# Causal mask, score scaling and row maximum of the attention softmax: moved from TensorE, VectorE and ScalarE into one VectorE pass over the score banks

A Trainium2 kernel in raw Bass, reviewed for correctness before it was run.

## The reference

~~~python
import numpy as np
import jax
import jax.numpy as jnp
def _softmax(x, axis=-1):
    return jax.nn.softmax(x, axis=axis)
def _gelu(x):
    return jax.nn.gelu(x, approximate=True)
def _silu(x):
    return jax.nn.silu(x)
def _sigmoid(x):
    return jax.nn.sigmoid(x)
def _layernorm(x, axis=-1, eps=1e-05):
    m = jnp.mean(x, axis=axis, keepdims=True)
    v = jnp.var(x, axis=axis, keepdims=True)
    return (x - m) / jnp.sqrt(v + eps)
def _scatter_add(tgt, idx, src, axis=0):
    return tgt.at[idx].add(src)
def _segment_sum(src, seg, n):
    return jax.ops.segment_sum(src, seg, n)
kernel_name = 'mk_macaron_d1_jaxref_r8_3975e0'
def setup_inputs(seed: int=0):
    np.random.seed(seed)
    _w = jnp.asarray
    def _L0_attn_setup():
        import jax, jax.numpy as jnp
        import numpy as np
        HEADS = 16
        KV_HEADS = 4
        DIM_HEAD = 128
        DIM = 256
        ROPE_BASE = 10000.0
        def rotate_half(t):
            t1, t2 = jnp.split(t, 2, axis=-1)
            return jnp.concatenate((-t2, t1), axis=-1)
        def apply_rotary(t, cos, sin):
            return t * cos + rotate_half(t) * sin
        key = jax.random.key(seed)
        ks = jax.random.split(key, 6)
        b, n = (4, 128)
        s = 1.0 / np.sqrt(DIM)
        x = jax.random.normal(ks[0], (b, n, DIM), dtype=jnp.float32)
        Wq = jax.random.normal(ks[1], (DIM, HEADS * DIM_HEAD), dtype=jnp.float32) * s
        Wk = jax.random.normal(ks[2], (DIM, KV_HEADS * DIM_HEAD), dtype=jnp.float32) * s
        Wv = jax.random.normal(ks[3], (DIM, KV_HEADS * DIM_HEAD), dtype=jnp.float32) * s
        Wo = jax.random.normal(ks[4], (HEADS * DIM_HEAD, DIM), dtype=jnp.float32) * s
        head_scale = 1.0 + 0.02 * jax.random.normal(ks[5], (1, HEADS, 1, 1), dtype=jnp.float32)
        return {'x': x, 'Wq': Wq, 'Wk': Wk, 'Wv': Wv, 'Wo': Wo, 'head_scale': head_scale}
    _L0_attn_in = _L0_attn_setup()
    def _L0_ffn_setup():
        import jax, jax.numpy as jnp
        import numpy as np
        D_MODEL = 256
        D_EXPERT = 1024
        EPS = 1e-08
        def ternary_quant(w):
            scale = jnp.mean(jnp.abs(w)) + EPS
            q = jnp.clip(jnp.round(w / scale), -1.0, 1.0) * scale
            return w + jax.lax.stop_gradient(q - w)
        key = jax.random.key(seed)
        k_x, k_up, k_gate, k_down = jax.random.split(key, 4)
        std_in = 1.0 / np.sqrt(D_MODEL)
        std_exp = 1.0 / np.sqrt(D_EXPERT)
        return {'x': jax.random.normal(k_x, (4, 256, D_MODEL), dtype=jnp.float32), 'W_up': jax.random.normal(k_up, (D_EXPERT, D_MODEL), dtype=jnp.float32) * std_in, 'W_gate': jax.random.normal(k_gate, (D_EXPERT, D_MODEL), dtype=jnp.float32) * std_in, 'W_down': jax.random.normal(k_down, (D_MODEL, D_EXPERT), dtype=jnp.float32) * std_exp}
    _L0_ffn_in = _L0_ffn_setup()
    _d = {'L0_attn_x': _L0_attn_in['x'], 'L0_attn_Wq': _L0_attn_in['Wq'], 'L0_attn_Wk': _L0_attn_in['Wk'], 'L0_attn_Wv': _L0_attn_in['Wv'], 'L0_attn_Wo': _L0_attn_in['Wo'], 'L0_attn_head_scale': _L0_attn_in['head_scale'], 'L0_ffn_W_up': _L0_ffn_in['W_up'], 'L0_ffn_W_gate': _L0_ffn_in['W_gate'], 'L0_ffn_W_down': _L0_ffn_in['W_down']}
    _x0 = _d['L0_attn_x']
    _d['L0_attn_x'] = jax.random.normal(jax.random.fold_in(jax.random.key(seed), 1), (16, 256, 256), dtype=_x0.dtype)
    del _x0
    return _d
def reference(L0_attn_x, L0_attn_Wq, L0_attn_Wk, L0_attn_Wv, L0_attn_Wo, L0_attn_head_scale, L0_ffn_W_up, L0_ffn_W_gate, L0_ffn_W_down):
    def _L0_attn_ref(x, Wq, Wk, Wv, Wo, head_scale):
        import jax, jax.numpy as jnp
        import numpy as np
        HEADS = 16
        KV_HEADS = 4
        DIM_HEAD = 128
        DIM = 256
        ROPE_BASE = 10000.0
        def rotate_half(t):
            t1, t2 = jnp.split(t, 2, axis=-1)
            return jnp.concatenate((-t2, t1), axis=-1)
        def apply_rotary(t, cos, sin):
            return t * cos + rotate_half(t) * sin
        b, n, _ = x.shape
        q = (x @ Wq).reshape(b, n, HEADS, DIM_HEAD).transpose(0, 2, 1, 3)
        k = (x @ Wk).reshape(b, n, KV_HEADS, DIM_HEAD).transpose(0, 2, 1, 3)
        v = (x @ Wv).reshape(b, n, KV_HEADS, DIM_HEAD).transpose(0, 2, 1, 3)
        inv_freq = 1.0 / ROPE_BASE ** (jnp.arange(0, DIM_HEAD, 2, dtype=jnp.float32) / DIM_HEAD)
        freqs = jnp.arange(n, dtype=jnp.float32)[:, None] * inv_freq[None, :]
        emb = jnp.concatenate((freqs, freqs), axis=-1)
        cos, sin = (jnp.cos(emb), jnp.sin(emb))
        q = apply_rotary(q, cos, sin)
        k = apply_rotary(k, cos, sin)
        rep = HEADS // KV_HEADS
        k = jnp.repeat(k, rep, axis=1)
        v = jnp.repeat(v, rep, axis=1)
        scale = 1.0 / jnp.sqrt(jnp.array(DIM_HEAD, dtype=x.dtype))
        scores = jnp.einsum('bhid,bhjd->bhij', q, k) * scale
        causal = jnp.tril(jnp.ones((n, n), dtype=bool))
        scores = jnp.where(causal, scores, jnp.finfo(scores.dtype).min)
        attn = jax.nn.softmax(scores, axis=-1)
        out = jnp.einsum('bhij,bhjd->bhid', attn, v)
        out = out * head_scale
        out = out.transpose(0, 2, 1, 3).reshape(b, n, HEADS * DIM_HEAD)
        return out @ Wo
    def _L0_ffn_ref(x, W_up, W_gate, W_down):
        import jax, jax.numpy as jnp
        import numpy as np
        D_MODEL = 256
        D_EXPERT = 1024
        EPS = 1e-08
        def ternary_quant(w):
            scale = jnp.mean(jnp.abs(w)) + EPS
            q = jnp.clip(jnp.round(w / scale), -1.0, 1.0) * scale
            return w + jax.lax.stop_gradient(q - w)
        wu = ternary_quant(W_up)
        wg = ternary_quant(W_gate)
        wd = ternary_quant(W_down)
        up = jnp.einsum('bsd,ed->bse', x, wu)
        gate = jnp.einsum('bsd,ed->bse', x, wg)
        hidden = jax.nn.silu(up) * gate
        return jnp.einsum('bse,de->bsd', hidden, wd)
    x = L0_attn_x
    x = x + 0.5 * _L0_ffn_ref(_layernorm(x, axis=-1), L0_ffn_W_up, L0_ffn_W_gate, L0_ffn_W_down)
    x = x + _L0_attn_ref(_layernorm(x, axis=-1), L0_attn_Wq, L0_attn_Wk, L0_attn_Wv, L0_attn_Wo, L0_attn_head_scale)
    x = x + 0.5 * _L0_ffn_ref(_layernorm(x, axis=-1), L0_ffn_W_up, L0_ffn_W_gate, L0_ffn_W_down)
    return x
_drawn_inputs = setup_inputs
def setup_inputs(seed=0):
    import zlib
    import numpy as np
    out = dict(_drawn_inputs(seed))
    spreads = {}
    factors = {}
    for name, (base, spread) in spreads.items():
        noise = np.random.default_rng([zlib.crc32(name.encode()), seed]).standard_normal(out[name].shape)
        drawn = base * np.exp(spread * noise) if base else spread * noise
        out[name] = jnp.asarray(drawn.astype(out[name].dtype))
    for name, factor in factors.items():
        out[name] = (out[name] * factor).astype(out[name].dtype)
    return out
~~~

## The kernel before

This version passed the check below.

Parts that the change does not touch are left out, as marked.

~~~python
from contextlib import ExitStack
import numpy as np
import concourse.bass as bass
from concourse import mybir
F32 = mybir.dt.float32
F16 = mybir.dt.float16
BF16 = mybir.dt.bfloat16
ALU = mybir.AluOpType
ACT = mybir.ActivationFunctionType
AX = mybir.AxisListType
BATCH, SEQ, D = 16, 256, 256
HEADS, KV, DH = 16, 4, 128
E = 1024
TOK = BATCH * SEQ
P = 128
DC = D // P
FC = E // P
TILE = 512
TILES = TOK // TILE
SUB = TILE // P
PAIRS = HEADS // 2
UNITS = 2 * BATCH
STEPS = BATCH * PAIRS
EPS = 1e-5
LNS = 16.0
WTOP = 1024.0
QS = 2.0 ** -7
VS = 2.0 ** -8
PS = 2.0 ** 12
HSC = 2.0 ** -5
MASKED = -1e36
def program(nc, x, wq, wk, wv, wo, hscale, wu, wg, wd, cos_t, sin_t, out):
    ctx = ExitStack()
    with ctx:
        def sb(name, shape, dt):
            return ctx.enter_context(nc.sbuf_tensor(name, shape, dt))
        def pb(name):
            return ctx.enter_context(nc.psum_tensor(name, [P, 512], F32))
        def sem(name):
            return ctx.enter_context(nc.semaphore(name))
        X = sb("X", [P, TOK // P * D], F32)
        XH = sb("XH", [P, DC, TOK], F16)
        XL = sb("XL", [P, DC, TOK], F16)
        TU = sb("TU", [P, DC, E], F16)
        TG = sb("TG", [P, DC, E], F16)
        TD = sb("TD", [P, FC, D], F16)
        WQH, WQL = (sb(n, [P, DC, HEADS * DH], F16) for n in ("WQH", "WQL"))
        WKH, WKL = (sb(n, [P, DC, KV * DH], F16) for n in ("WKH", "WKL"))
        WVH, WVL = (sb(n, [P, DC, KV * DH], F16) for n in ("WVH", "WVL"))
        WOH, WOL = (sb(n, [P, HEADS, D], F16) for n in ("WOH", "WOL"))
        ARENA = sb("ARENA", [P, 8192], F32)
        RQ, RO = ARENA[:, 0:4096], ARENA[:, 4096:8192]
        OH = ARENA[:, 0:2048].bitcast(F16)
        OL = ARENA[:, 2048:4096].bitcast(F16)
        IDF = sb("IDF", [P, P], F32)
        IDB = sb("IDB", [P, P], BF16)
        MASK = sb("MASK", [P, P], BF16)
        SCR = sb("SCR", [P, 9216], F32)
        RU, RG, RD = (SCR[:, i * 2048:(i + 1) * 2048] for i in range(3))
        RK, RV = SCR[:, 7168:8192], SCR[:, 8192:9216]
        def pieces(lo, hi, dt, b):
            a = SCR[:, lo:hi]
            return (a.bitcast(dt) if dt is not F32 else a).rearrange("p (b n) -> p b n", b=b)
        SG, H32 = pieces(0, 1024, F32, 2), pieces(1024, 2048, F32, 2)
        HH, HL = pieces(2048, 3072, F16, 4), pieces(3072, 4096, F16, 4)
        XN = pieces(6144, 7168, F32, 4)
        M1, M2, QK = pieces(0, 1024, F32, 2), pieces(1024, 2048, F32, 2), pieces(2048, 3072, F32, 2)
        QH, QL = pieces(3072, 3584, F16, 2), pieces(3584, 4096, F16, 2)
        KH, KL = pieces(4096, 4608, F16, 2), pieces(4608, 5120, F16, 2)
        VH, VL = pieces(5120, 5376, F16, 2), pieces(5376, 5632, F16, 2)
        EX = SCR[:, 5632:7168].rearrange("p (b h n) -> p b h n", b=2, h=2)
        PH = SCR[:, 7168:7936].bitcast(F16).rearrange("p (b h n) -> p b h n", b=2, h=2)
        PL = SCR[:, 7936:8704].bitcast(F16).rearrange("p (b h n) -> p b h n", b=2, h=2)
        XN2 = pieces(8704, 9216, F32, 2)
        COS = sb("COS", [P, 256], F32)
        SIN = sb("SIN", [P, 256], F32)
        ST = sb("ST", [P, 4, 6], F32)
        MV = sb("MV", [P, 4, 2], F32)
        VE = sb("VE", [P, 4], F32)
        RSTD = sb("RSTD", [P, 4], F32)
        NEGHALF = sb("NEGHALF", [P, 4], F32)
        HS = sb("HS", [P, HEADS], F32)
        PSUMS = sb("PSUMS", [P, 4], F32)
        FSC = sb("FSC", [P, 4], F32)
        FHALF = sb("FHALF", [P, 4], F32)
        FNEG = sb("FNEG", [P, 4], F32)
        FREC = sb("FREC", [P, 4], F32)
        SU16 = sb("SU16", [P, 1], F32)
        CS = sb("CS", [P, 1], F32)
        CY0 = sb("CY0", [P, 1], F32)
        CY = sb("CY", [P, 1], F32)
        PMAX = sb("PMAX", [P, 8], F32)
        AMAX = sb("AMAX", [P, 8], F32)
        AM4 = sb("AM4", [P, 4], F32)
        AMG = sb("AMG", [P, 4], F32)
        AREC = sb("AREC", [P, 4], F32)
        AFAC = sb("AFAC", [P, 4], F32)
        SCQ0 = sb("SCQ0", [P, 1], F32)
        SCQ = sb("SCQ", [P, 1], F32)
        CW0 = sb("CW0", [P, 1], F32)
        CW = sb("CW", [P, 1], F32)
        NM0 = sb("NM0", [P, 2, 4], F32)
        NM = sb("NM", [P, 2, 4], F32)
        RS = sb("RS", [P, 2, 4], F32)
        RI = sb("RI", [P, 2, 4], F32)
        bank = [pb(f"bank{i}") for i in range(8)]
        UB, GB, YB, TB = bank[0:2], bank[2:4], bank[4:6], bank[6:8]
        PJ, SBK, OB, WB = bank[0:2], bank[2:4], bank[4], bank[5]
        xin = [sem(f"x_in{i}") for i in range(3)]
        ffn_raw = [sem(f"ffn_raw{i}") for i in range(3)]
        attn_raw, hs_in, tab_in = sem("attn_raw"), sem("hs_in"), sem("tab_in")
        consts = sem("consts_ready")
        neghalf = sem("neghalf_ready")
        f_part_act = sem("f_partial_gate")
        f_part, f_tot, f_sc, tern_a, tern = (sem(n) for n in ("f_partial", "f_total", "f_scales", "tern_cmp", "ternary_ready"))
        a_sc_dve = sem("a_scale_steps")
        hs_mul, a_part, a_tot, a_sc = sem("wo_head_scaled"), sem("a_partial"), sem("a_total"), sem("a_scales")
        w_hi, w_ready = sem("w_hi"), sem("attn_weights_ready")
        ln_st, ln_mv, ln_ve, ln_rs, ln_xn, ln_t, ln_xh, ln_xl = (
            sem("ln_" + n) for n in ("stats", "meanvar", "vareps", "rstd", "xn", "turned", "xh", "xl"))
        ff = [{n: sem(f"{n}_{l}") for n in ("u_done", "g_done", "silu_done", "h_done", "hh_done", "hl_done",
                                            "down_done", "y_done", "x_done")} for l in range(2)]
        out_done = sem("out_done")
        proj, mul, add, qk_hi, qk_lo, v_hi, v_lo = (
            sem(n) for n in ("proj_done", "rope_mul", "rope_add", "qk_hi", "qk_lo", "v_hi", "v_lo"))
        s_done, mx, nm, ex, rcp, pn = (
            sem(n) for n in ("scores_done", "max_done", "max_scaled", "exp_done", "recip_done", "probs_normed"))
        pt_t, p_hi, p_lo, o_done, oh, ol = (
            sem(n) for n in ("probs_turned", "probs_hi", "probs_lo", "o_done", "o_hi", "o_lo"))
        w_done, x2, a_st, a_mv, a_ve, a_rs, a_xn, a_xh, a_xl = (
            sem("at_" + n) for n in ("wo_done", "x2", "stats", "meanvar", "vareps", "rstd", "xn", "xh", "xl"))
        xv = x.rearrange("b (t p) d -> p (b t) d", p=P)
        ov = out.rearrange("b (t p) d -> p (b t) d", p=P)
        XV = X[:, :].rearrange("p (j d) -> p j d", d=D)
        def wait(eng, s, value):
            if not isinstance(value, int) or value > 0:
                eng.wait_ge(s, value)
        def wait_alone(eng, s, value):
            if not isinstance(value, int):
                value = eng.to_reg(value)
                eng.wait_ge(consts, 6)
            eng.wait_ge(s, value)
        BLOCKS = ((0, 128), (128, 384))
        flat = lambda a: a[:, :, :].rearrange("p c n -> p (c n)")
        CUTS = [(RK, WKH, WKL, 0, 1), (RV, WVH, WVL, 0, 2)] + [(RQ, WQH, WQL, o, 0) for o in range(0, 4096, 1024)]
        CUTS += [(RO, WOH, WOL, o, 3) for o in range(0, 4096, 1024)]
        def real(b, i, lag):
            return not isinstance(b, int) or 0 <= PAIRS * b + i - lag < STEPS
        def ln_jobs(n):
            if isinstance(n, int) and n == 0:
                return (1, 1), None
            if isinstance(n, int) and n == TILES - 1:
                return None, (2 * n, n - 1)
            return (2 * n, n + 1), (2 * n + 1, n - 1)
        def ends(b):
            return None if isinstance(b, int) and not 0 <= b - 2 < BATCH else b - 2
        def batches(eng, body):
            body(0)
            body(1)
# ... lines 160 to 162 left out
        def turned_rows(j):
            return 2 * STEPS + 2 * j
        def for_tiles(eng, body):
            body(0)
            with eng.Fori(1, TILES) as n:
# ... lines 168 to 176 left out
            sp.dma_start(RK, wk.rearrange("(c p) e -> p c e", p=P)).then_inc(attn_raw, 16)
            sp.dma_start(RV, wv.rearrange("(c p) e -> p c e", p=P)).then_inc(attn_raw, 16)
            sp.dma_start(RQ, wq.rearrange("(c p) e -> p c e", p=P)).then_inc(attn_raw, 16)
            sp.dma_start(XV[:, 8:32, :], xv[:, 8:32, :]).then_inc(xin[2], 16)
            with sp.Fori(0, TILES) as n:
                sp.wait_ge(ff[1]["x_done"], n * SUB + SUB)
                sp.dma_start(ov[:, bass.ds(n * SUB, SUB), :], XV[:, bass.ds(n * SUB, SUB), :]).then_inc(out_done, 16)
            sp.wait_ge(out_done, 16 * TILES)
        @block.gpsimd
        def _(gp):
            gp.memset(NEGHALF[:, :], -0.5).then_inc(neghalf, 1)
            gp.memset(IDF[:, :], 0.0).then_inc(consts, 1)
            gp.memset(IDB[:, :], 0.0).then_inc(consts, 1)
            gp.memset(MASK[:, :], 0.0).then_inc(consts, 1)
            gp.wait_ge(consts, 3)
            for m in (IDF, IDB):
                gp.affine_select(out=m[:, :], in_=m[:, :], compare_op=ALU.not_equal, fill=1.0, base=0,
                                 pattern=[[-1, P]], channel_multiplier=1).then_inc(consts, 1)
            gp.affine_select(out=MASK[:, :], in_=MASK[:, :], compare_op=ALU.is_ge, fill=MASKED, base=0,
                             pattern=[[-1, P]], channel_multiplier=1).then_inc(consts, 1)
            gp.wait_ge(f_part, 2)
            gp.wait_ge(f_part_act, 1)
            gp.partition_all_reduce(FSC[:, 0:3], PSUMS[:, 0:3], P, bass.bass_isa.ReduceOp.add).then_inc(f_tot, 1)
            def rstd(q):
                wait(gp, ln_xn, 4 * q)
                wait_alone(gp, ln_mv, 4 * q + 4)
                gp.tensor_scalar(VE[:, :], MV[:, :, 1], 1.0 / LNS ** 2, EPS / LNS ** 2, ALU.mult, ALU.add).then_inc(ln_ve, 1)
                gp.wait_ge(ln_ve, q + 1)
                gp.tensor_tensor(RSTD[:, :], VE[:, :], NEGHALF[:, :], ALU.pow).then_inc(ln_rs, 1)
            def ffn(layer, n, jobs):
                s = ff[layer]
# ... lines 208 to 214 left out
            def rope_add(r, m):
                wait(gp, qk_lo, r - 1)
                gp.wait_ge(mul, r + 1)
                gp.tensor_tensor(QK[:, m, :], M1[:, m, :], M2[:, m, :], ALU.add).then_inc(add, 1)
            def rope_lo(r, m, hi, lo):
                gp.wait_ge(qk_hi, r + 1)
                gp.tensor_tensor(lo, QK[:, m, :], hi, ALU.subtract).then_inc(qk_lo, 1)
            def rows_rstd(e):
                wait_alone(gp, a_mv, 2 * e + 2)
                gp.tensor_scalar(VE[:, 0:2], MV[:, 0:2, 1], 1.0 / LNS ** 2, EPS / LNS ** 2, ALU.mult, ALU.add).then_inc(a_ve, 1)
                gp.wait_ge(a_ve, e + 1)
                gp.tensor_tensor(RSTD[:, 0:2], VE[:, 0:2], NEGHALF[:, 0:2], ALU.pow).then_inc(a_rs, 1)
            def norm(e, par):
                wait_alone(gp, rcp, e + 1)
                for hh in range(2):
                    for blk, (lo, hi) in enumerate(BLOCKS):
                        c = 2 * hh + blk
                        last = gp.tensor_scalar(EX[:, par, hh, lo:hi], EX[:, par, hh, lo:hi], RI[:, par, c:c + 1], PS, ALU.mult, ALU.mult)
                    last.then_inc(pn, 1)
            def batch(b):
                for i in range(PAIRS):
# ... lines 236 to 253 left out
            gp.wait_ge(a_part, 6)
            gp.partition_all_reduce(AMAX[:, 0:6], PMAX[:, 0:6], P, bass.bass_isa.ReduceOp.max).then_inc(a_tot, 1)
            ffn(0, 1, ln_jobs(1))
            with gp.Fori(2, TILES - 1) as n:
# ... lines 258 to 263 left out
        def _(act):
# ... lines 265 to 272 left out
            def ffn(layer, n, jobs):
                s = ff[layer]
                for f in range(FC):
                    j = FC * n + f
                    act.wait_ge(s["u_done"], j + 1)
                    wait(act, s["h_done"], j - 1)
                    act.activation(SG[:, f % 2, :], UB[f % 2][:, :], ACT.Silu, scale=SU16[:, 0:1]).then_inc(s["silu_done"], 1)
                    act.wait_ge(s["h_done"], j + 1)
                    wait(act, s["down_done"], j - 3)
                    act.copy(HH[:, f % 4, :], H32[:, f % 2, :]).then_inc(s["hh_done"], 1)
                    if f in (3, 6) and jobs[f // 6]:
# ... lines 284 to 291 left out
            def weights(n, f):
# ... lines 293 to 299 left out
                if (0 <= cut < 6 and n == 1) or (6 <= cut < 10):
                    act.wait_ge(a_sc, 1)
                    raw, hi, _, o, c = CUTS[cut]
                    act.mul(flat(hi)[:, o:o + 1024], raw[:, o:o + 1024], AFAC[:, c:c + 1]).then_inc(w_hi, 1)
            def rows_hi(e, j, c):
                act.copy(XH[:, c, bass.ds(e * SEQ + j * P, P)], TB[c][:, 384:512]).then_inc(a_xh, 1)
            act.wait_ge(ffn_raw[1], 16)
            act.activation(flat(TG), RG, ACT.Abs, accum_out=PSUMS[:, 1:2]).then_inc(f_part_act, 1)
            ln_hi(0, 0)
            act.wait_ge(f_sc, 3)
            ffn(0, 0, ln_jobs(0))
            ffn(0, 1, ln_jobs(1))
            with act.Fori(2, TILES - 1) as n:
                ffn(0, n, ln_jobs(n))
            ffn(0, TILES - 1, ln_jobs(TILES - 1))
            def batch(b):
                for i in range(PAIRS):
                    g, k = divmod(i, 4)
                    u, t = 2 * b + g, PAIRS * b + i
                    if real(b, i, 2):
                        e, par = t - 2, i % 2
                        act.wait_ge(nm, e + 1)
                        wait(act, pt_t, 2 * e - 2)
                        for hh in range(2):
                            for blk, (lo, hi) in enumerate(BLOCKS):
                                c = 2 * hh + blk
                                last = act.activation(EX[:, par, hh, lo:hi], SBK[hh][:, lo:hi], ACT.Exp, bias=NM[:, par, c:c + 1],
                                                      scale=SCQ[:, 0:1], accum_out=RS[:, par, c:c + 1])
                            last.then_inc(ex, 1)
                    if real(b, i, 4):
                        e = t - 4
                        act.wait_ge(o_done, e + 1)
                        h = 2 * ((i - 4) % PAIRS) * SEQ
                        act.mul(OH[:, h:h + 2 * SEQ], OB[:, :], 1.0 / PS).then_inc(oh, 1)
                    if k == 3 and real(b, i, 0):
                        act.wait_ge(proj, 6 * u + 6)
                        wait(act, o_done, 4 * u)
                        act.mul(VH[:, :, :].rearrange("p j n -> p (j n)"), PJ[1][:, :], VS).then_inc(v_hi, 1)
                    if isinstance(b, int) and b + i == 0:
                        ln_hi(2 * TILES - 1, TILES - 1)
                    rows = i in (2, 3) and ends(b) is not None
                    for hh in range(2):
                        if real(b, i, 3):
                            e = t - 3
                            act.wait_ge(pt_t, 2 * e + hh + 1)
                            wait(act, o_done, e - 1)
                            act.copy(PH[:, (i - 3) % 2, hh, :], TB[hh][:, 0:384]).then_inc(p_hi, 1)
                        elif rows:
# ... lines 348 to 350 left out
                    if real(b, i, 0):
                        r, m = 5 * u + 1 + k, (5 * g + 1 + k) % 2
                        if k == 0:
                            act.wait_ge(add, r)
                            wait(act, s_done, 8 * u - 8)
                            act.copy(KH[:, g, :], QK[:, 1 - m, :]).then_inc(qk_hi, 1)
                        act.wait_ge(add, r + 1)
                        wait(act, s_done, 2 * t - 2)
                        act.copy(QH[:, i % 2, :], QK[:, m, :]).then_inc(qk_hi, 1)
            batches(act, batch)
            for_tiles(act, lambda n: ffn(1, n, (None, None)))
        @block.tensor
        def _(pe):
            def turn(q):
                wait(pe, ln_xl, 2 * q)
                for s in range(SUB):
                    pe.wait_ge(ln_xn, 4 * q + s + 1)
# ... lines 368 to 373 left out
            def up(layer, n, f):
                s = ff[layer]
                j = FC * n + f
                cols = bass.ds(n * TILE, TILE)
                wait(pe, s["silu_done"], j - 1)
                for a, xs in enumerate((XH, XL)):
                    for c in range(DC):
                        last = pe.matmul(UB[f % 2][:, :], TU[:, c, f * P:(f + 1) * P], xs[:, c, cols],
                                         start=a + c == 0, stop=a + c == 2)
                last.then_inc(s["u_done"], 1)
                wait(pe, s["h_done"], j - 1)
                for a, xs in enumerate((XH, XL)):
                    for c in range(DC):
# ... lines 387 to 389 left out
            def down(layer, n, f):
# ... lines 391 to 393 left out
                if f == 0:
                    wait(pe, s["x_done"], SUB * n)
                if f == 0 and isinstance(n, int) and n == 0:
                    pe.wait_ge(*((tern, 3), (x2, UNITS))[layer])
                for sub in range(SUB):
                    for a, hs in enumerate((HH, HL)):
                        last = pe.matmul(YB[sub // 2][:, (sub % 2) * D:(sub % 2 + 1) * D], hs[:, f % 4, sub * P:(sub + 1) * P],
                                         TD[:, f, :], start=f == 0 and a == 0 and sub % 2 == 0,
                                         stop=f == FC - 1 and a == 1, skip_group_check=True)
                last.then_inc(s["down_done"], 1)
            def ffn(layer, n, jobs, prev):
                for f in range(FC):
                    up(layer, n, f)
                    if f >= 2:
                        down(layer, n, f - 2)
                    elif prev:
                        down(layer, n - 1, f + FC - 2)
                    if f in (2, 6) and jobs[f // 6]:
                        turn(jobs[f // 6][0])
                    if layer == 1 and isinstance(n, int) and n == 0 and f in (2, 4):
                        turn_rows(BATCH - 1, (f - 2) // 2)
            pe.wait_ge(consts, 6)
            turn(0)
            pe.wait_ge(tern, 2)
            pe.wait_ge(ln_xl, 2)
            ffn(0, 0, ln_jobs(0), False)
            pe.wait_ge(ln_xl, 4)
            ffn(0, 1, ln_jobs(1), True)
            with pe.Fori(2, TILES - 1) as n:
                pe.wait_ge(ln_xl, 4 * n - 2)
                ffn(0, n, ln_jobs(n), True)
            pe.wait_ge(ln_xl, 4 * TILES - 6)
            ffn(0, TILES - 1, ln_jobs(TILES - 1), True)
            down(0, TILES - 1, FC - 2)
            down(0, TILES - 1, FC - 1)
            def pairs(dst, lh, ll, rh, rl, n, start, stop):
                todo = [(l, r, c) for l, r in ((lh, rh), (lh, rl), (ll, rh)) for c in range(n)]
                for x, (l, r, c) in enumerate(todo):
# ... lines 432 to 441 left out
            def project_v(dst, b, g):
                for j in range(2):
                    rows = bass.ds(b * SEQ + j * P, P)
                    w = slice(g * 256, g * 256 + 256)
                    last = pairs(dst[:, j * 256:(j + 1) * 256], lambda c: XH[:, c, rows], lambda c: XL[:, c, rows],
                                 lambda c: WVH[:, c, w], lambda c: WVL[:, c, w], DC, j == 0, j == 1)
                last.then_inc(proj, 1)
            def scores(t, i, u):
                pe.wait_ge(qk_lo, 5 * u + i % 4 + 2)
                g, kv = i // 4, i % 4 // 2
                for hh in range(2):
                    wait(pe, ex, 2 * t + hh - 1)
                    bk = SBK[hh]
                    for blk, (lo, hi) in enumerate(BLOCKS):
                        q = [a[:, i % 2, hh * SEQ + blk * P:hh * SEQ + (blk + 1) * P] for a in (QH, QL)]
                        k = [a[:, g, kv * SEQ:kv * SEQ + hi - lo] for a in (KH, KL)]
                        pairs(bk[:, lo:hi], lambda c: q[0], lambda c: q[1], lambda c: k[0], lambda c: k[1], 1, blk == 0, False)
                        last = pe.matmul(bk[:, hi - P:hi], IDB[:, :], MASK[:, :], start=False, stop=blk == 1,
                                         skip_group_check=True)
                    last.then_inc(s_done, 1)
            def values(t, i, u):
                kv = i % 4 // 2
                pe.wait_ge(v_lo, u + 1)
                wait(pe, ol, t)
                vs = slice(kv * DH, (kv + 1) * DH)
                for hh in range(2):
                    pe.wait_ge(p_lo, 2 * t + hh + 1)
                    ph, pl = PH[:, i % 2, hh, :], PL[:, i % 2, hh, :]
                    o = hh * SEQ
                    pairs(OB[:, o:o + 256], lambda c: VH[:, 0, vs], lambda c: VL[:, 0, vs],
                          lambda c: ph[:, 0:256], lambda c: pl[:, 0:256], 1, hh == 0, False)
                    last = pairs(OB[:, o + 128:o + 256], lambda c: VH[:, 1, vs], lambda c: VL[:, 1, vs],
                                 lambda c: ph[:, 256:384], lambda c: pl[:, 256:384], 1, False, hh == 1)
                last.then_inc(o_done, 1)
            def turn_probs(t, i, e, j):
                for hh in range(2):
                    wait(pe, p_lo, 2 * t + hh - 1)
                    if e is not None and j in (1, 2):
                        pe.wait_ge(a_xl, 4 * e + 2 * j + hh - 1)
                    pe.wait_ge(pn, 2 * t + hh + 1)
                    for blk in range(3):
                        last = pe.transpose(TB[hh][:, blk * P:(blk + 1) * P], EX[:, i % 2, hh, blk * P:(blk + 1) * P], IDF[:, :])
# ... lines 484 to 487 left out
            def turn_rows(e, j):
# ... lines 489 to 491 left out
                for c in range(DC):
                    pe.transpose(TB[c][:, 384:512], XN2[:, j, c * P:(c + 1) * P], IDF[:, :]).then_inc(pt_t, 1)
            def output(b, i):
                pe.wait_ge(ol, PAIRS * (b - 1) + i + 1)
                if i == 0:
                    wait(pe, x2, 2 * (b - 1))
                for h in (2 * i, 2 * i + 1):
                    for j in range(2):
# ... lines 500 to 504 left out
            def batch(b):
                for i in range(PAIRS):
# ... lines 507 to 511 left out
                    if real(b, i, 0):
                        if k == 0:
                            wait(pe, mul, 5 * u)
                            project_qk(PJ[0], WKH, WKL, 2 * g, b)
                            wait(pe, v_lo, u)
                        else:
                            pe.wait_ge(mul, 5 * u + k)
# ... lines 519 to 540 left out
        def _(ve):
# ... lines 542 to 547 left out
            def center(q, tile):
                ve.wait_ge(ln_rs, q + 1)
                wait(ve, ln_t, 2 * q)
                for s in range(SUB):
                    ve.tensor_scalar(XN[:, s, :], X[:, bass.ds(tile * (SUB * D) + s * D, D)], MV[:, s, 0:1],
                                     RSTD[:, s:s + 1], ALU.subtract, ALU.mult).then_inc(ln_xn, 1)
            def ln_lo(q, tile):
                for c in range(DC):
# ... lines 556 to 558 left out
            def residual(layer, tile):
                s = ff[layer]
                ve.wait_ge(s["down_done"], FC * tile + FC)
                for sub in range(SUB):
                    rows = X[:, bass.ds(tile * (SUB * D) + sub * D, D)]
                    ve.scalar_tensor_tensor(rows, YB[sub // 2][:, (sub % 2) * D:(sub % 2 + 1) * D], CY[:, 0:1], rows,
                                            ALU.mult, ALU.add).then_inc(s["x_done"], 1)
            def ffn(layer, n, jobs, prev):
                s = ff[layer]
                ahead, behind = jobs
                for f in range(FC):
                    j = FC * n + f
                    ve.wait_ge(s["silu_done"], j + 1)
                    ve.wait_ge(s["g_done"], j + 1)
                    wait(ve, s["hl_done"], j - 1)
                    ve.scalar_tensor_tensor(H32[:, f % 2, :], SG[:, f % 2, :], CS[:, 0:1], GB[f % 2][:, :],
                                            ALU.mult, ALU.mult).then_inc(s["h_done"], 1)
                    if layer == 0 and isinstance(n, int):
                        weights(n, f)
# ... lines 578 to 594 left out
            def weights(n, f):
                maxima = {2: (RK, 0, 1024, 1), 3: (RV, 0, 1024, 2), 4: (RQ, 0, 2048, 0), 5: (RQ, 2048, 4096, 4),
                          6: (RO, 0, 2048, 3), 7: (RO, 2048, 4096, 5)}
                if n == 0 and f in maxima:
# ... lines 599 to 601 left out
                    if f == 6:
                        ve.wait_ge(hs_mul, HEADS)
                    ve.tensor_reduce(PMAX[:, c:c + 1], raw[:, a:z], AX.X, ALU.max, apply_absolute_value=True).then_inc(a_part, 1)
                if n == 1 and f == 0:
                    scales()
                cut = f - 2 if n == 1 else f + 5 if n == TILES - 1 else -1
                if (0 <= cut < 6 and n == 1) or (6 <= cut < 10):
                    ve.wait_ge(w_hi, cut + 1)
                    raw, hi, lo, o, c = CUTS[cut]
                    ve.scalar_tensor_tensor(flat(lo)[:, o:o + 1024], raw[:, o:o + 1024], AFAC[:, c:c + 1],
                                            flat(hi)[:, o:o + 1024], ALU.mult, ALU.subtract).then_inc(w_ready, 1)
            def scales():
                ve.wait_ge(a_tot, 1)
                ve.tensor_scalar(AM4[:, :], AMAX[:, 0:4], 1e-18, None, ALU.max).then_inc(a_sc_dve, 1)
                ve.wait_ge(a_sc_dve, 1)
                ve.tensor_tensor(AMG[:, 1:3], AM4[:, 1:3], AM4[:, 1:3], ALU.max)
                ve.tensor_tensor(AMG[:, 0:1], AM4[:, 0:1], AMAX[:, 4:5], ALU.max)
                ve.tensor_tensor(AMG[:, 3:4], AM4[:, 3:4], AMAX[:, 5:6], ALU.max).then_inc(a_sc_dve, 1)
                ve.wait_ge(a_sc_dve, 2)
                ve.reciprocal(AREC[:, :], AMG[:, :])
                ve.tensor_tensor(SCQ0[:, :], AMG[:, 0:1], AMG[:, 1:2], ALU.mult)
                ve.tensor_tensor(CW0[:, :], AMG[:, 2:3], AMG[:, 3:4], ALU.mult).then_inc(a_sc_dve, 1)
                ve.wait_ge(a_sc_dve, 3)
                ve.tensor_scalar(SCQ[:, :], SCQ0[:, :], DH ** -0.5 / (WTOP * LNS * QS) ** 2, None, ALU.mult)
                ve.tensor_scalar(CW[:, :], CW0[:, :], 1.0 / (VS * WTOP * LNS * WTOP), None, ALU.mult)
                ve.tensor_scalar(AFAC[:, :], AREC[:, :], WTOP, None, ALU.mult).then_inc(a_sc, 1)
            ve.wait_ge(ffn_raw[0], 16)
            ve.tensor_reduce(PSUMS[:, 0:1], RU, AX.X, ALU.add, apply_absolute_value=True).then_inc(f_part, 1)
            ve.wait_ge(xin[0], 16)
            stats(0, 0)
            ve.wait_ge(ffn_raw[2], 16)
            ve.tensor_reduce(PSUMS[:, 2:3], RD, AX.X, ALU.add, apply_absolute_value=True).then_inc(f_part, 1)
            ve.wait_ge(consts, 6)
            center(0, 0)
            ve.wait_ge(f_tot, 1)
            ve.tensor_scalar(FSC[:, 0:3], FSC[:, 0:3], 1.0 / (D * E), 1e-8, ALU.mult, ALU.add).then_inc(f_sc, 1)
            ve.wait_ge(f_sc, 1)
            ve.tensor_scalar(SU16[:, :], FSC[:, 0:1], 1.0 / LNS, None, ALU.mult)
            ve.tensor_tensor(CY0[:, :], FSC[:, 0:1], FSC[:, 1:2], ALU.mult)
            ve.tensor_scalar(FHALF[:, 0:3], FSC[:, 0:3], 0.5, None, ALU.mult)
            ve.tensor_scalar(FNEG[:, 0:3], FSC[:, 0:3], -0.5, None, ALU.mult)
            ve.reciprocal(FREC[:, 0:1], FSC[:, 0:1]).then_inc(f_sc, 1)
            ve.wait_ge(f_sc, 2)
            ve.tensor_tensor(CY[:, :], CY0[:, :], FSC[:, 2:3], ALU.mult)
            ve.tensor_scalar(CS[:, :], FREC[:, 0:1], HSC, None, ALU.mult).then_inc(f_sc, 1)
            for i, (r, t) in enumerate(((RU, TU), (RG, TG), (RD, TD))):
                ve.wait_ge(ffn_raw[i], 16)
                if i == 1:
                    ve.wait_ge(f_part_act, 1)
                ve.tensor_scalar(flat(t), r, FNEG[:, i:i + 1], None, ALU.is_lt).then_inc(tern_a, 1)
                ve.wait_ge(tern_a, i + 1)
                ve.scalar_tensor_tensor(flat(t), r, FHALF[:, i:i + 1], flat(t), ALU.is_gt, ALU.subtract).then_inc(tern, 1)
# ... lines 654 to 663 left out
            ve.wait_ge(tab_in, 32)
            def rope_mul(r, m, bk):
                wait(ve, add, r - 1)
                two = lambda a: a.rearrange("p (h n) -> p h n", h=2)
                for dst, d0, d1, s0, s1, tb in ((M1, 0, 128, 0, 128, COS), (M2, 0, 64, 64, 128, SIN), (M2, 64, 128, 0, 64, SIN)):
                    last = ve.tensor_tensor(two(dst[d0:d1, m, :]), two(bk[s0:s1, :]),
                                            tb[s0:s1, :].unsqueeze(1).to_broadcast([s1 - s0, 2, SEQ]), ALU.mult)
                last.then_inc(mul, 1)
            def batch(b):
                for i in range(PAIRS):
                    g, k = divmod(i, 4)
                    u, t = 2 * b + g, PAIRS * b + i
                    if real(b, i, 2):
                        e, par = t - 2, i % 2
                        for hh in range(2):
                            ve.wait_ge(s_done, 2 * e + hh + 1)
                            for blk, (lo, hi) in enumerate(BLOCKS):
                                c = 2 * hh + blk
                                last = ve.tensor_reduce(NM0[:, par, c:c + 1], SBK[hh][:, lo:hi], AX.X, ALU.max, negate=True)
                            last.then_inc(mx, 1)
                        ve.wait_ge(mx, 2 * e + 2)
                        wait(ve, ex, 2 * e - 2)
                        ve.tensor_scalar(NM[:, par, :], NM0[:, par, :], SCQ[:, 0:1], None, ALU.mult).then_inc(nm, 1)
                    if i == 0 and ends(b) is not None:
                        rows_stats(ends(b))
                    if real(b, i, 0):
                        r, m = 5 * u + 1 + k, (5 * g + 1 + k) % 2
                        if k == 0:
                            ve.wait_ge(proj, 6 * u + 1)
                            rope_mul(r - 1, 1 - m, PJ[0])
                        ve.wait_ge(proj, 6 * u + 2 + k)
                        rope_mul(r, m, PJ[(k + 1) % 2])
                    if isinstance(b, int) and b + i == 0:
                        ve.wait_ge(ff[0]["x_done"], SUB * TILES)
                        stats(2 * TILES - 1, TILES - 1)
                        center(2 * TILES - 1, TILES - 1)
                        ln_lo(2 * TILES - 1, TILES - 1)
                    if real(b, i, 2):
                        ve.wait_ge(ex, 2 * e + 2)
                        wait(ve, pn, 2 * e - 2)
                        ve.reciprocal(RI[:, par, :], RS[:, par, :]).then_inc(rcp, 1)
                    if real(b, i, 4):
                        ve.wait_ge(oh, t - 3)
                        h = 2 * ((i - 4) % PAIRS) * SEQ
                        ve.scalar_tensor_tensor(OL[:, h:h + 2 * SEQ], OB[:, :], 1.0 / PS, OH[:, h:h + 2 * SEQ],
                                                ALU.mult, ALU.subtract).then_inc(ol, 1)
                    if k == 3 and real(b, i, 0):
                        ve.wait_ge(v_hi, u + 1)
                        ve.scalar_tensor_tensor(VL[:, :, :].rearrange("p j n -> p (j n)"), PJ[1][:, :], VS,
                                                VH[:, :, :].rearrange("p j n -> p (j n)"), ALU.mult, ALU.subtract).then_inc(v_lo, 1)
                    if i == 1 and ends(b) is not None:
                        rows_center(ends(b))
                    for hh in range(2):
                        if i in (2, 3) and ends(b) is not None:
                            ve.wait_ge(a_xh, 4 * ends(b) + 2 * (i - 2) + hh + 1)
                        if real(b, i, 3):
                            ve.wait_ge(p_hi, 2 * (t - 3) + hh + 1)
                            par = (i - 3) % 2
                            ve.tensor_tensor(PL[:, par, hh, :], TB[hh][:, 0:384], PH[:, par, hh, :], ALU.subtract).then_inc(p_lo, 1)
                        if i in (2, 3) and ends(b) is not None:
                            rows_lo(ends(b), i - 2, hh)
            def rows_stats(e):
                ve.wait_ge(w_done, e + 1)
                rows = [X[:, bass.ds(e * (2 * D) + j * D, D)] for j in range(2)]
                for j in range(2):
                    ve.scalar_tensor_tensor(rows[j], WB[:, j * 256:(j + 1) * 256], CW[:, 0:1], rows[j], ALU.mult, ALU.add).then_inc(x2, 1)
                for j in range(2):
                    wait_alone(ve, x2, 2 * e + j + 1)
# ... lines 732 to 735 left out
            def rows_center(e):
                ve.wait_ge(a_rs, e + 1)
                for j in range(2):
                    ve.tensor_scalar(XN2[:, j, :], X[:, bass.ds(e * (2 * D) + j * D, D)], MV[:, j, 0:1], RSTD[:, j:j + 1],
                                     ALU.subtract, ALU.mult).then_inc(a_xn, 1)
            def rows_lo(e, j, c):
                cols = bass.ds(e * SEQ + j * P, P)
# ... lines 743 to 762 left out
def kernel(**inputs):
# ... lines 764 to 775 left out
    for name, a in data.items():
        arrays["in_" + name] = np.ascontiguousarray(a)
        args.append(nc.dram_tensor("in_" + name, a.shape, mybir.dt.from_np(a.dtype), kind="ExternalInput").ap())
    args.append(nc.dram_tensor("out", (BATCH, SEQ, D), F32, kind="ExternalOutput").ap())
# ... lines 780 to 782 left out
~~~

## The change

The version takes the causal mask off TensorE, which added it with an identity matmul after each score block. One VectorE `tensor_tensor_reduce` per block now adds an fp32 mask to the scores in PSUM, multiplies by the negated softmax scale, and reduces by minimum. That reduction gives the exponent bias (minus the scaled row maximum) directly. ScalarE then evaluates `Exp` with `scale=-1.0` on the rewritten bank and waits per head on `mx`, so the `NM0` buffer, the `nm` semaphore and the separate scaling instruction go away.

~~~diff
--- before.py
+++ after.py
@@ -52,10 +52,9 @@
         RQ, RO = ARENA[:, 0:4096], ARENA[:, 4096:8192]
         OH = ARENA[:, 0:2048].bitcast(F16)
         OL = ARENA[:, 2048:4096].bitcast(F16)
         IDF = sb("IDF", [P, P], F32)
-        IDB = sb("IDB", [P, P], BF16)
-        MASK = sb("MASK", [P, P], BF16)
+        MASK = sb("MASK", [P, 2 * P], F32)
         SCR = sb("SCR", [P, 9216], F32)
         RU, RG, RD = (SCR[:, i * 2048:(i + 1) * 2048] for i in range(3))
         RK, RV = SCR[:, 7168:8192], SCR[:, 8192:9216]
         def pieces(lo, hi, dt, b):
@@ -98,9 +97,8 @@
         SCQ0 = sb("SCQ0", [P, 1], F32)
         SCQ = sb("SCQ", [P, 1], F32)
         CW0 = sb("CW0", [P, 1], F32)
         CW = sb("CW", [P, 1], F32)
-        NM0 = sb("NM0", [P, 2, 4], F32)
         NM = sb("NM", [P, 2, 4], F32)
         RS = sb("RS", [P, 2, 4], F32)
         RI = sb("RI", [P, 2, 4], F32)
         bank = [pb(f"bank{i}") for i in range(8)]
@@ -122,10 +120,10 @@
                                             "down_done", "y_done", "x_done")} for l in range(2)]
         out_done = sem("out_done")
         proj, mul, add, qk_hi, qk_lo, v_hi, v_lo = (
             sem(n) for n in ("proj_done", "rope_mul", "rope_add", "qk_hi", "qk_lo", "v_hi", "v_lo"))
-        s_done, mx, nm, ex, rcp, pn = (
-            sem(n) for n in ("scores_done", "max_done", "max_scaled", "exp_done", "recip_done", "probs_normed"))
+        s_done, mx, ex, rcp, pn = (
+            sem(n) for n in ("scores_done", "max_done", "exp_done", "recip_done", "probs_normed"))
         pt_t, p_hi, p_lo, o_done, oh, ol = (
             sem(n) for n in ("probs_turned", "probs_hi", "probs_lo", "o_done", "o_hi", "o_lo"))
         w_done, x2, a_st, a_mv, a_ve, a_rs, a_xn, a_xh, a_xl = (
             sem("at_" + n) for n in ("wo_done", "x2", "stats", "meanvar", "vareps", "rstd", "xn", "xh", "xl"))
@@ -137,9 +135,9 @@
                 eng.wait_ge(s, value)
         def wait_alone(eng, s, value):
             if not isinstance(value, int):
                 value = eng.to_reg(value)
-                eng.wait_ge(consts, 6)
+                eng.wait_ge(consts, 4)
             eng.wait_ge(s, value)
         BLOCKS = ((0, 128), (128, 384))
         flat = lambda a: a[:, :, :].rearrange("p c n -> p (c n)")
         CUTS = [(RK, WKH, WKL, 0, 1), (RV, WVH, WVL, 0, 2)] + [(RQ, WQH, WQL, o, 0) for o in range(0, 4096, 1024)]
@@ -185,15 +183,13 @@
         @block.gpsimd
         def _(gp):
             gp.memset(NEGHALF[:, :], -0.5).then_inc(neghalf, 1)
             gp.memset(IDF[:, :], 0.0).then_inc(consts, 1)
-            gp.memset(IDB[:, :], 0.0).then_inc(consts, 1)
             gp.memset(MASK[:, :], 0.0).then_inc(consts, 1)
-            gp.wait_ge(consts, 3)
-            for m in (IDF, IDB):
-                gp.affine_select(out=m[:, :], in_=m[:, :], compare_op=ALU.not_equal, fill=1.0, base=0,
-                                 pattern=[[-1, P]], channel_multiplier=1).then_inc(consts, 1)
-            gp.affine_select(out=MASK[:, :], in_=MASK[:, :], compare_op=ALU.is_ge, fill=MASKED, base=0,
+            gp.wait_ge(consts, 2)
+            gp.affine_select(out=IDF[:, :], in_=IDF[:, :], compare_op=ALU.not_equal, fill=1.0, base=0,
+                             pattern=[[-1, P]], channel_multiplier=1).then_inc(consts, 1)
+            gp.affine_select(out=MASK[:, P:2 * P], in_=MASK[:, P:2 * P], compare_op=ALU.is_ge, fill=MASKED, base=0,
                              pattern=[[-1, P]], channel_multiplier=1).then_inc(consts, 1)
             gp.wait_ge(f_part, 2)
             gp.wait_ge(f_part_act, 1)
             gp.partition_all_reduce(FSC[:, 0:3], PSUMS[:, 0:3], P, bass.bass_isa.ReduceOp.add).then_inc(f_tot, 1)
@@ -317,15 +313,15 @@
                     g, k = divmod(i, 4)
                     u, t = 2 * b + g, PAIRS * b + i
                     if real(b, i, 2):
                         e, par = t - 2, i % 2
-                        act.wait_ge(nm, e + 1)
                         wait(act, pt_t, 2 * e - 2)
                         for hh in range(2):
+                            act.wait_ge(mx, 2 * e + hh + 1)
                             for blk, (lo, hi) in enumerate(BLOCKS):
                                 c = 2 * hh + blk
                                 last = act.activation(EX[:, par, hh, lo:hi], SBK[hh][:, lo:hi], ACT.Exp, bias=NM[:, par, c:c + 1],
-                                                      scale=SCQ[:, 0:1], accum_out=RS[:, par, c:c + 1])
+                                                      scale=-1.0, accum_out=RS[:, par, c:c + 1])
                             last.then_inc(ex, 1)
                     if real(b, i, 4):
                         e = t - 4
                         act.wait_ge(o_done, e + 1)
@@ -411,9 +407,9 @@
                     if f in (2, 6) and jobs[f // 6]:
                         turn(jobs[f // 6][0])
                     if layer == 1 and isinstance(n, int) and n == 0 and f in (2, 4):
                         turn_rows(BATCH - 1, (f - 2) // 2)
-            pe.wait_ge(consts, 6)
+            pe.wait_ge(consts, 4)
             turn(0)
             pe.wait_ge(tern, 2)
             pe.wait_ge(ln_xl, 2)
             ffn(0, 0, ln_jobs(0), False)
@@ -454,11 +450,9 @@
                     bk = SBK[hh]
                     for blk, (lo, hi) in enumerate(BLOCKS):
                         q = [a[:, i % 2, hh * SEQ + blk * P:hh * SEQ + (blk + 1) * P] for a in (QH, QL)]
                         k = [a[:, g, kv * SEQ:kv * SEQ + hi - lo] for a in (KH, KL)]
-                        pairs(bk[:, lo:hi], lambda c: q[0], lambda c: q[1], lambda c: k[0], lambda c: k[1], 1, blk == 0, False)
-                        last = pe.matmul(bk[:, hi - P:hi], IDB[:, :], MASK[:, :], start=False, stop=blk == 1,
-                                         skip_group_check=True)
+                        last = pairs(bk[:, lo:hi], lambda c: q[0], lambda c: q[1], lambda c: k[0], lambda c: k[1], 1, blk == 0, blk == 1)
                     last.then_inc(s_done, 1)
             def values(t, i, u):
                 kv = i % 4 // 2
                 pe.wait_ge(v_lo, u + 1)
@@ -621,18 +615,18 @@
                 ve.reciprocal(AREC[:, :], AMG[:, :])
                 ve.tensor_tensor(SCQ0[:, :], AMG[:, 0:1], AMG[:, 1:2], ALU.mult)
                 ve.tensor_tensor(CW0[:, :], AMG[:, 2:3], AMG[:, 3:4], ALU.mult).then_inc(a_sc_dve, 1)
                 ve.wait_ge(a_sc_dve, 3)
-                ve.tensor_scalar(SCQ[:, :], SCQ0[:, :], DH ** -0.5 / (WTOP * LNS * QS) ** 2, None, ALU.mult)
+                ve.tensor_scalar(SCQ[:, :], SCQ0[:, :], -DH ** -0.5 / (WTOP * LNS * QS) ** 2, None, ALU.mult)
                 ve.tensor_scalar(CW[:, :], CW0[:, :], 1.0 / (VS * WTOP * LNS * WTOP), None, ALU.mult)
                 ve.tensor_scalar(AFAC[:, :], AREC[:, :], WTOP, None, ALU.mult).then_inc(a_sc, 1)
             ve.wait_ge(ffn_raw[0], 16)
             ve.tensor_reduce(PSUMS[:, 0:1], RU, AX.X, ALU.add, apply_absolute_value=True).then_inc(f_part, 1)
             ve.wait_ge(xin[0], 16)
             stats(0, 0)
             ve.wait_ge(ffn_raw[2], 16)
             ve.tensor_reduce(PSUMS[:, 2:3], RD, AX.X, ALU.add, apply_absolute_value=True).then_inc(f_part, 1)
-            ve.wait_ge(consts, 6)
+            ve.wait_ge(consts, 4)
             center(0, 0)
             ve.wait_ge(f_tot, 1)
             ve.tensor_scalar(FSC[:, 0:3], FSC[:, 0:3], 1.0 / (D * E), 1e-8, ALU.mult, ALU.add).then_inc(f_sc, 1)
             ve.wait_ge(f_sc, 1)
@@ -675,16 +669,14 @@
                     u, t = 2 * b + g, PAIRS * b + i
                     if real(b, i, 2):
                         e, par = t - 2, i % 2
                         for hh in range(2):
-                            ve.wait_ge(s_done, 2 * e + hh + 1)
+                            wait_alone(ve, s_done, 2 * e + hh + 1)
                             for blk, (lo, hi) in enumerate(BLOCKS):
                                 c = 2 * hh + blk
-                                last = ve.tensor_reduce(NM0[:, par, c:c + 1], SBK[hh][:, lo:hi], AX.X, ALU.max, negate=True)
+                                last = ve.tensor_tensor_reduce(SBK[hh][:, lo:hi], SBK[hh][:, lo:hi], MASK[:, 256 - (hi - lo):256],
+                                                               SCQ[:, 0:1], 3e38, ALU.add, ALU.min, NM[:, par, c:c + 1])
                             last.then_inc(mx, 1)
-                        ve.wait_ge(mx, 2 * e + 2)
-                        wait(ve, ex, 2 * e - 2)
-                        ve.tensor_scalar(NM[:, par, :], NM0[:, par, :], SCQ[:, 0:1], None, ALU.mult).then_inc(nm, 1)
                     if i == 0 and ends(b) is not None:
                         rows_stats(ends(b))
                     if real(b, i, 0):
                         r, m = 5 * u + 1 + k, (5 * g + 1 + k) % 2
~~~

## The check

The check is the build for the chip, then a run in the instruction-level simulator with its race detector on. The run must end, and the outputs must be finite and agree with the reference within bounds. The ways it can end:

A. it passes
B. a data race: two accesses to the same memory (SBUF, PSUM or DRAM) that nothing orders, a PSUM bank conflict among them
C. a semaphore race: a wait that different increments can meet, or an increment or clear that is not ordered with a wait and can change what the wait sees
D. deadlock or hang: instructions wait on each other for ever, whether the build finds the cycle, the simulator stops, or the run times out
E. NaN or inf turns up in an output or on the way
F. wrong values: finite, but they differ from the reference by more than the check allows
G. a read of memory that was never written or still holds another tile's data, or an access out of bounds
H. the build refuses the kernel: no space, an operand or instruction that the hardware rules do not allow, or a check of the builder such as low-precision accumulation
I. the chip stops the program with an error

## The review, before the run

**The new VectorE instruction deserves the least trust.**
- `ve.tensor_tensor_reduce(SBK[hh][:, lo:hi], SBK[hh][:, lo:hi], MASK[...], SCQ[:, 0:1], 3e38, ALU.add, ALU.min, NM[...])` must mean out = (in0 + in1)·scale, with the minimum taken of out starting from 3e38. If scaling came before the mask add, or the minimum were taken before scaling, every masked row would break.
- The negated `SCQ`, the `min` and the `scale=-1.0` form a consistent set under the first meaning.
- The call also needs a [P,1] operand as scale and `min` as the reduction. Nothing else in the kernel uses the call, so the builder's rules are the open point.
- Operand placement is legal. There is one PSUM tensor input and one SBUF input, and the PSUM write is fp32. The Trainium skill's PSUM page allows VectorE one PSUM tensor input and 4-byte PSUM writes.

**Numerics.**
- `-DH ** -0.5` parses as −(128^−0.5).
- `(WTOP*LNS*QS)**2` is 128² = 16384, so the constant is about −5.4e-6. With weight maxima near 0.28, `SCQ` is about −4e-7.
- A masked element becomes about +4e29. That is finite, never the minimum, and gives exp(−4e29) = 0.
- For live elements the exponent is −SBK + NM = |scq|·(s − max). The diagonal is always live, so no row sum is zero.

**Mask layout.**
- Block (0,128) uses `MASK[:, 128:256]`, the triangle. Block (128,384) uses `MASK[:, 0:256]`, zeros followed by the triangle.
- Partitions are queries, as they were with the identity matmul. Both halves are written by the memset.

**`consts`.** There are now two memsets and two selects, so the total is 4. The gpsimd wait is 2, and the visible waits in `wait_alone`, PE and VE are all 4. VE waits on it before `center(0, 0)`, so the mask is ready long before the scores.

**`SBK` banks.**
- PE writes after `wait(pe, ex, 2 * t + hh - 1)`, which covers exp of (t−1, hh).
- VE rewrites after `s_done` ≥ 2e+hh+1. ACT reads after `mx` ≥ 2e+hh+1.
- ACT may now read bank `SBK[0]` while VE works on `SBK[1]`. These are different banks, so there is no collision.

**`NM` reuse without `wait(ve, ex, 2 * e - 2)`.**
- VE writes `NM[par]` for pair e after `s_done`(e, hh). PE raised that only after `ex` ≥ 2e+hh−1, which is at least 2e−2.
- At e = 2, hh = 0 that is ex ≥ 3, and 2 is enough. Order is kept transitively.
- The two heads use disjoint columns.

**`RS` and `EX`.** ACT keeps `wait(act, pt_t, 2 * e - 2)`. That implies `pn`, and hence `rcp`, for e−2, so the reciprocal has read the old sums.

**`mx` counts.** There are two increments per pair in VE order, and ACT waits for 2e+1 then 2e+2. The increment sits on the second block's instruction, the same pattern the old `tensor_reduce` pair used.

**Dropped self-wait on `mx`.** The VE reuses that remain visible are ordered by other waits: `M1`/`M2` by `add`, `RI` by `pn`, and `MV` by the `a_rs`/`a_xh` chain. `SCQ` is complete before use through `a_sc` → `w_hi`.

**PSUM accumulation.** `pairs(..., blk == 0, blk == 1)` starts on the first block and stops on the second, as `project_v` does. The start clears the bank's bits, so block 1 overwrites. VE writes do not change those bits, and the next pair starts afresh.

**Deadlock.** No new wait is stronger than an old one. ACT only swaps the order of two waits it needed anyway.

**Register waits.**
- `wait_alone` adds two register waits to each VE trip, 16 per loop body. This is a small register-pressure risk.
- On ACT, a lone register wait already stands before `act.mul`, so one before `activation` should build.

**Space.** `MASK` grows by 768 bytes while `IDB` and `NM0` leave. The total is near 193 KB per partition, and the Trainium skill's SBUF page gives about 208 KiB usable.

**Leftovers.** No visible line still uses `IDB`, `NM0` or `nm`.

Chances: A 76%, B 4%, C 1%, D 2%, E 2%, F 4%, G 1%, H 9%, I 1%.

Forecast: A

## The result

The version passed the check.

## Which parts matter

Each of these was run through the same check:

- the change without its part at lines 126 to 141 (from `s_done, mx, nm, ex, rcp, pn = (`) of the kernel before: deadlocked ("DeadlockException: Deadlock detected! / simulate(): machine quiescent with 21 timeline(s) still parked — deadlock: /   core 0 I-173: parked on SemWait { wait: SyncWait { sync_type: semaphore, id: 109, ant_name: Some("consts_ready"), wait_mode: sem_ge_imm, wait_value: Some(6), wait_reg: None }, receive_overhead_ns: 8 }")

## Why

The version passed, so the build accepted `tensor_tensor_reduce`, the race detector found nothing and the values agreed. The orderings below are read from the code. The run with one part left out shows that a `consts` wait for 6 is no longer met.

**`consts`.** The new gpsimd code raises it four times: two memsets and two `affine_select` calls, all before `gp.wait_ge(f_part, 2)`. The visible waits ask for 4, apart from gpsimd's own wait for 2 before the selects. In the run that kept the old lines 126 to 141, `wait_alone` still asked for 6. The only other difference was an unused `nm` semaphore. That run deadlocked on `consts_ready` with `wait_value: Some(6)`. The four increments stand first in code order, at the head of the gpsimd block, and the waits of `wait_alone` come later. No instruction held back a fifth increment, because none exists. Which engine issued I-173 is not shown.

**Arithmetic.** The matching values fit out = (score + mask)·`SCQ`, with the minimum taken of out. A masked element is −1e36 times about −4e-7, or about +4e29. It never wins the `min`, and `Exp` with `scale=-1.0` sends it to zero. A live element gives exp(−out + `NM`), which is exp of the scaled score minus the row maximum. A positive `SCQ` would have let the masked −4e29 win, putting the weight of most rows on masked keys; not run.

**Mask columns.** `MASK[:, 256 - (hi - lo):256]` gives the triangle alone for the first block and zeros followed by the triangle for the second. The memset covers both halves.

**`SBK`.**
- PE rewrites `SBK[hh]` for pair t only after `wait(pe, ex, 2 * t + hh - 1)`. The right side is the count reached once pair t−1, head hh, is exponentiated.
- VectorE rewrites the bank in place after `s_done` reaches 2e+hh+1.
- ScalarE reads it after `act.wait_ge(mx, 2 * e + hh + 1)`. With 2e+1 for both heads, ScalarE could read `SBK[1]` while VectorE still rewrote it; not run.

**`NM`.** The direct wait `wait(ve, ex, 2 * e - 2)` is gone. VectorE writes pair e, head hh, after `s_done`, which PE raised after `ex` reached 2e+hh−1. ScalarE finished with the same slot, from pair e−2, by 2e−2. At e = 2, head 0, this is 3 against 2. The chain runs through the single score bank per head; a looser PE wait would have to be checked against `NM` again.

**Accumulation.** `blk == 0` starts the bank and `blk == 1` now stops it, where the mask matmul stopped it before. The next pair starts the bank afresh, so the bytes VectorE wrote are overwritten.

**Not settled.** No run isolates the arithmetic order of the instruction, the sign of `SCQ`, the switch of `s_done` to `wait_alone`, or the dropped `ex` wait. Whether a plain `ve.wait_ge` on `s_done` would have built is also not run.

## On a chip

The pass does not show that the chip evaluates this `tensor_tensor_reduce`, in place in PSUM with a `min` reduction, in the same order of add, scale and reduce; nothing shown covers it. ScalarE on `SBK[0]` beside VectorE on `SBK[1]` should be safe there too, because the Trainium skill's "PSUM — Partial Sum Buffer" page reports that pairs on different banks run clean, and the `s_done`, `mx` and `ex` waits in the code keep the engines apart within one bank.

## The review in hindsight

The forecast of A was right. The deciding step was to treat the new instruction's arithmetic, the dropped `ex` wait and the `consts` count as separate doubts and to close the last two with numbers. The line "so the total is 4" fits both runs: the waits for 4 were met in the passing run, and the wait for 6 was not met in the run with the left-out part.

The builder's rules were left open, and the 9 percent on H reflected that; the run closed it. The arithmetic order was left as a condition, and the matching values fit it.

There is one small flaw. "`wait_alone` adds two register waits to each VE trip" is not accurate. The `s_done` waits were already there with register values, and what `wait_alone` adds is a `to_reg` and a `consts` wait in front of each. The same new `consts` waits make "No new wait is stronger than an old one" slightly too broad, although 4 is reached early and VectorE has already waited for it before `center(0, 0)`.

## What to carry to other kernels

When a change removes increments from a semaphore, recount them and search every wait on it, those inside helper functions included; here one helper still asking for 6 of 4 was enough to deadlock. When a direct wait is dropped because a new instruction takes over, write down the chain that still orders the reuse, with the counts at the first reuse, and note which buffer's depth the chain depends on. When mask, scale and maximum are fused, follow one masked and one live element through the signs.
